# A change to a kernel

A Trainium2 kernel in raw Bass. Each change is traced through the code before it is run; then its result is given, and at the end why.

## The inputs

From the reference program:

~~~python
kernel_name = 'mk_cond_resid_d4_seqx_r4_557a2e'
~~~

The reference program's inputs, by name, type and shape:

~~~text
x: float32 [8, 256, 256]
itok_B_0_2: int32 [8]
fside_Bx8_0: float32 [8, 8]
condB_sharedgateprob: float32 [8]
itok_B_0_8: int32 [8]
itok_B_0_7: int32 [8]
L0_cond_expert_wi: float32 [4, 256, 1024]
L0_cond_expert_wo: float32 [4, 1024, 256]
L0_cond_share_wi: float32 [3, 256, 1024]
L0_cond_share_wo: float32 [3, 1024, 256]
L0_cond_gate_vecs: float32 [3, 4]
L0_cond_gate_w1: float32 [1024, 256]
L0_cond_gate_w2: float32 [256, 4]
L1_cond_Wg: float32 [8, 256, 1024]
L1_cond_Wu: float32 [8, 256, 1024]
L1_cond_Wd: float32 [8, 1024, 256]
L1_cond_Sg: float32 [256, 1024]
L1_cond_Su: float32 [256, 1024]
L1_cond_Sd: float32 [1024, 256]
L2_cond_W1: float32 [10, 256, 64]
L2_cond_b1: float32 [10, 64]
L2_cond_W2: float32 [10, 64, 256]
L2_cond_b2: float32 [10, 256]
L2_cond_gamma: float32 [10, 256]
L2_cond_beta: float32 [10, 256]
L3_cond_weight: float32 [8, 256, 256]
L3_cond_bias: float32 [8, 256]
~~~

## The kernel

This version passes the check below. Parts that the changes do not touch are left out, as marked.

~~~python
import concourse.bass as bass
from concourse import mybir
from contextlib import ExitStack
B, S, D, F = 8, 256, 256, 1024
P = 128
DT = D // P
FT = F // P
NB = 4
BLK = B * S // NB
NSH = 3
NE1 = 9
A2 = 64
# ... lines 13 to 16 left out
L0_STEPS = NJ * FT
L0_ALL = NB * L0_STEPS
EX_STEPS = 4 * FT
EX_CH = EX_STEPS // 2
SUMS = [0, 1, 0, 1, 0, 1, 0]
PLAIN0 = 4 + 4 * NSH
LAST_JOBS = [(0, BLK), (BLK, BLK), (2 * BLK, BLK), (3 * BLK, S), (3 * BLK + S, S)]
NS = NE1 - 1
PAIRS = FT // 2
NSS = NS * 2 * PAIRS
GU_AT = [0, 1, 3, 4]
D_AT = [2, 2, 5, 5]
L1_CH = 6
SLOT = 18 * 1024
TILES = [(0, 0), (1, 1), (1, 0), (0, 1)]
RING = [0, 1, 2, 0]
STAGES = ["x2a", "x2b", "up", "hid", "down", "res", "square", "scale", "var", "eps", "diag", "rstd",
# ... lines 34 to 43 stand in the diff
    q = (k + 1) // 2
    if k == 0 or (k % 2 == 1) != (q % 4 == 0):
        return None
    if first and q == 5 or last_block and q in (9, EX_CH):
        return None
    return q
def local_step(k):
    return FT * job_of_expert(k // FT) + k % FT
def stream_table():
    sh = lambda j, m, h: ("plain", 1 + 4 * j + 2 * h + m)
    t = [("plain", 0), sh(0, 0, 0), sh(0, 1, 0), sh(0, 0, 1), sh(0, 1, 1),
         sh(1, 0, 0), sh(1, 1, 0), sh(1, 0, 1), ("expert", 0), ("expert", 1), ("expert", 2), ("expert", 3), ("expert", 4), ("expert", 5),
# ... lines 56 to 64 left out
def build(nc, xT_d, sh_d, ex_d, l1_d, types_d, types_row_d, gvec_d, gw1_d, gw2_d, prob_d, sgate_d, w1_d, w2_d, b1_d, cols_d, w3_d, bias_d, ident_d, out_d):
# ... lines 66 to 81 left out
    W = place("weights", [P, 6, 2, FT * D], f32r)
# ... lines 83 to 86 left out
    xh = place("x_hi", [P, DT, B * S], f32r)
    xl = place("x_lo", [P, DT, B * S], f32r)
    acc = place("shared_sums", [P, NSH, DT, BLK], f32)
    gw1 = place("gate_w1", [P, 8, D], f32)
    hid = place("hidden", [P, 2, 2, BLK], f32r)
# ... lines 92 to 126 left out
    dnl = [place(f"last_down{s}", [P, 2, 2, D], f32r, over="weights", skip=(48 + 4 * s) * K1) for s in range(PAIRS)]
    ostage = place("out_stage", [P, 2, 4, D], f32, over="weights", skip=8 * K1)
    w3 = [place(f"l3_w{b}", [P, 2, DT * D], f32r, over="weights", skip=(4 * b if b < 2 else 64 + 4 * (b - 2)) * K1)
          for b in range(B)]
    w2 = [place(f"l2_w2_{b}", [A2, 2, D], f32r, over=where_in, skip=2 * K1 * at)
          for b, (where_in, at) in enumerate([("hidden", 2), ("hidden", 3), ("expert_in", 2), ("expert_in", 3),
                                              ("weights", 46), ("weights", 47), ("expert_out", 2), ("expert_out", 3)])]
    biasb = place("l3_bias", [P, B, D], f32, over="shared_sums")
    diag = place("rstd_diag", [P, 4, P], f32, over="shared_sums", skip=4 * B * D)
    ident = place("ident", [P, P], f32, over="shared_sums", skip=4 * B * D + 16 * P)
    small = 4 * B * D + 20 * P
    cols = place("l2_cols", [P, B, 6], f32, over="shared_sums", skip=small)
    b1 = place("l2_b1", [A2, B], f32, over="shared_sums", skip=small + 192)
    var = place("variance", [P, 4], f32, over="shared_sums", skip=small + 224)
    rstd = place("rstd", [P, 4], f32, over="shared_sums", skip=small + 256)
# ... lines 142 to 151 left out
    with ctx:
        def bank(name, n):
            return ctx.enter_context(nc.psum_tensor(name, [P, n, 512], f32))
        def sem(name):
            return ctx.enter_context(nc.semaphore(name))
        up_ps = bank("up", 4)
        sums = [bank("sum0", 2), bank("sum1", 2)]
        unit_ps = [sums[0], sums[0], sums[0], up_ps[:, 2:4], sums[0]]
        raw_full = [sem(f"raw_full{i}") for i in range(RAW)]
        warm = sem("warm")
        const_full, gw1_full = sem("const_full"), sem("gw1_full")
        idx_full = sem("idx_full")
        consts = sem("consts")
        softp = sem("softp")
        softe = sem("softe")
        w_hi, w_lo = sem("w_hi"), sem("w_lo")
        exin_hi, exin_lo = sem("exin_hi"), sem("exin_lo")
        exout_hi, exout_lo = sem("exout_hi"), sem("exout_lo")
        up_done, down_done = sem("up_done"), sem("down_done")
        hid_hi, hid_lo = sem("hid_hi"), sem("hid_lo")
        sum_taken = sem("sum_taken")
        silu_done, gated_done = sem("silu_done"), sem("gated_done")
        gate_part, gate_up, gate_prod, gate_logits = sem("gate_part"), sem("gate_up"), sem("gate_prod"), sem("gate_logits")
        gate_shift, gate_exp = sem("gate_shift"), sem("gate_exp")
        x_mixed, x_hi, x_lo = sem("x_mixed"), sem("x_hi_done"), sem("x_lo_done")
        chain = sem("dve_chain")
        small_full = sem("small_full")
        x2_done, x2_hi, x2_lo = sem("x2_done"), sem("x2_hi"), sem("x2_lo")
        ident_full, w3_added = sem("ident_full"), sem("w3_added")
        w2_centered, b2_sum, b2_done = sem("w2_centered"), sem("b2_sum"), sem("b2_done")
        l2_up, l2_hid, l2_down = sem("l2_up"), sem("l2_hid"), sem("l2_down")
        var_done = sem("var_done")
        centered, sq_low, sq_high = sem("centered"), sem("sq_low"), sem("sq_high")
# ... lines 185 to 190 stand in the diff
        c_done = [sem("gate_tiles"), sem("up_tiles")]
        sil_done, gat_done, hi_done, lo_done = sem("silu_tiles"), sem("gated_tiles"), sem("tile_hi"), sem("tile_lo")
        w_sum, xt_sum, xt_hi, xt_lo = sem("w_sums"), sem("x_sums"), sem("x_sums_hi"), sem("x_sums_lo")
        out_ready, stored = sem("out_ready"), [sem("stored0"), sem("stored1")]
        def ss_of(e, j, s):
            return (2 * e + j) * PAIRS + s
        def x_block_of(j, i):
            return slice((2 * j + i) * BLK, (2 * j + i + 1) * BLK)
        def gate_ps(tb):
            return sums[0 if isinstance(tb, int) and tb == NB else 1]
        def ex_slot(n):
            return slice(n // 2 % 2 * S, (n // 2 % 2 + 1) * S)
        def last_steps(step, hooks):
            for T in range(40):
                job = T // FT
                step(T, *LAST_JOBS[job])
                for h in hooks.get(T, []):
                    h()
        def placed(stages):
# ... lines 210 to 216 stand in the diff
            return b + 3
# ... lines 218 to 223 stand in the diff
        def raw_fill(key):
            return 16 * (AT[key] // RAW + 1)
        def late_fill(b):
            key = ("plain", PLAIN0 + L1_CH * NE1 + b)
            before = sum(1 for bb in range(b) if raw_slot(("plain", PLAIN0 + L1_CH * NE1 + bb)) == raw_slot(key))
            return raw_fill(key) + 32 * (before + 1)
        SMALL = 5
        late_small = 3 * B
        @block.sync
        def _(sp):
            def chunk_free(key, more=0):
                c = AT[key] - RAW
# ... lines 236 to 265 left out
            for kind, n in STREAM[:EX_CH + PLAIN0]:
# ... lines 267 to 273 left out
                elif n == 0 or n > 4 * NSH:
# ... lines 275 to 290 left out
            sp.wait_ge(a_done[1], 4 * NSS)
            sp.dma_start(ident[:], ident_d).then_inc(ident_full, 16)
            for b in range(B):
# ... lines 294 to 299 left out
                sp.dma_start(cols[:, b], cols_d[langs[b]]).then_inc(small_full, 16)
                sp.dma_start(b1[:, b:b + 1], b1_d[langs[b]]).then_inc(small_full, 16)
                sp.dma_start(biasb[:, b], bias_d[subjs[b]].to_broadcast([P, D])).then_inc(small_full, 16)
            for i in range(len(LAST_JOBS)):
                _, _, t, c, n = unit(i)
                for part in range(2):
                    h = n // 2
                    sp.wait_ge(out_ready, 2 * i + part + 1)
                    sp.dma_start(out_d[t + part * h:t + (part + 1) * h].rearrange("(q p) n -> p q n", p=P),
                                 ostage[:, i % 2, (c + part * h) // P:(c + (part + 1) * h) // P]).then_inc(stored[i % 2], 16)
            sp.wait_ge(stored[0], 96)
            sp.wait_ge(stored[1], 64)
        @block.tensor
        def _(pe):
# ... lines 314 to 356 left out
            def l0_down(tb, n, first):
# ... lines 358 to 371 left out
                if job[0] == "shared":
                    N = BLK
# ... lines 374 to 376 left out
                else:
                    N = S
# ... lines 379 to 409 left out
            def pair_down(k, d):
                e, j, s = k // (2 * PAIRS), k // PAIRS % 2, k % PAIRS
                f, to = TILES[d]
                pe.wait_ge(lo_done, 4 * k + d + 1)
                if j == 0:
                    pe.wait_ge(w_lo, PLAIN0 + L1_CH * e + D_AT[s] + 1)
                if s == 0 and d < 2:
                    pe.wait_ge(sum_taken, NB * NJ + 2 * (2 * e + j) - 1 + to)
                    if k == 0 and to:
                        pe.wait_ge(gate_shift, NB)
                for m in range(DT):
                    c = slice(m * P, (m + 1) * P)
                    last = product(sums[1 - to][:, m, :], dn[s][:, 0, f, c], dn[s][:, 1, f, c], hi[:, d], lo[:, d],
                                   s == 0 and d < 2, s == PAIRS - 1 and d >= 2)
                last.then_inc(d_done, 1)
# ... lines 425 to 430 left out
            def pair_up(e, j, s):
                k = ss_of(e, j, s)
                t0, t1 = x_block_of(j, 0), x_block_of(j, 1)
                r11, r21, r22 = (xh[:, 0, t0], xl[:, 0, t0]), (xh[:, 1, t0], xl[:, 1, t0]), (xh[:, 1, t1], xl[:, 1, t1])
                x1, x2, x3, x4 = ((xt[j][:, 0, i], xt[j][:, 1, i]) for i in range(4))
                A, Bk = (up_ps[:, 0], up_ps[:, 2]), (up_ps[:, 1], up_ps[:, 3])
                def first_products(m):
                    if k == 0:
                        pe.wait_ge(hid_lo, L0_ALL - 3 + 2 * m)
                    else:
                        pe.wait_ge((sil_done, gat_done)[m], 4 * k)
                    block_product(A[m], s, m, 0, r11, True).then_inc(a_done[m], 1)
                    if k == 0:
                        pe.wait_ge(hid_lo, L0_ALL - 2 + 2 * m)
                    else:
                        pe.wait_ge(c_done[m], 3 * k)
                    block_product(Bk[m], s, m, 1, r21, True).then_inc(b_done[m], 1)
                def second_products(m):
                    pe.wait_ge(q_done[m], 3 * k + 1)
                    block_product(A[m], s, m, 4, x2, False).then_inc(a_done[m], 1)
                    pe.wait_ge(c_done[m], 3 * k + 1)
                    block_product(Bk[m], s, m, 5, x3, True).then_inc(b_done[m], 1)
                def third_products(m):
                    pe.wait_ge(q_done[m], 3 * k + 2)
                    block_product(A[m], s, m, 3, x1, False).then_inc(a_done[m], 1)
                    pe.wait_ge(q_done[m], 3 * k + 3)
                    block_product(Bk[m], s, m, 2, x4, False).then_inc(b_done[m], 1)
                def fourth_product(m):
                    pe.wait_ge(c_done[m], 3 * k + 2)
                    block_product(A[m], s, m, 6, r22, False).then_inc(a_done[m], 1)
                def earlier(d):
                    if k:
                        pair_down(k - 1, d)
# ... lines 464 to 482 left out
                earlier(2)
                if fresh:
                    pe.wait_ge(xt_lo, 4 * j + 4)
                third_products(0)
                third_products(1)
                if k == 0:
                    gate_first(NB)
                earlier(3)
                if fresh:
                    pe.wait_ge(x_lo, 2 * j + 2)
                fourth_product(0)
# ... lines 494 to 507 stand in the diff
                        c = slice(b * P, (b + 1) * P)
                        last = product(ps, gul[f // 2][:, 0, m, c], gul[f // 2][:, 1, m, c],
                                       xh[:, dt, tok:tok + N], xl[:, dt, tok:tok + N], dt == 0, dt == DT - 1)
                last.then_inc(up_done, 1)
            def last_down(n, N):
                pe.wait_ge(hid_lo, L0_ALL + n + 1)
                job, f = n // FT, n % FT
                if f == 0:
                    if job:
                        pe.wait_ge(x2_done, DT * job)
                    else:
                        pe.wait_ge(sum_taken, NB * NJ + 4 * NS - 1)
                if n < FT and n % 2 == 0:
                    pe.wait_ge(w_lo, PLAIN0 + L1_CH * NS + D_AT[n // 2] + 1)
                for dt in range(DT):
                    c = slice(dt * P, (dt + 1) * P)
                    last = product(sums[1][:, dt, 0:N], dnl[f // 2][:, 0, f % 2, c], dnl[f // 2][:, 1, f % 2, c],
                                   hi[:, f % 2, 0:N], lo[:, f % 2, 0:N], f == 0, f == FT - 1)
                last.then_inc(down_done, 1)
            def b2_stage():
                pe.wait_ge(small_full, 16 * late_small)
                pe.wait_ge(sum_taken, NB * NJ + 4 * NS)
                pe.matmul(unit_ps[0][:, 1, 0:DT * B], ones[:], cols[:, :, 0:DT], start=True, stop=True).then_inc(b2_sum, 1)
            def l2_up_stage(i):
                b0, nb, t0, c0, n = unit(i)
                pe.wait_ge(w_lo, PLAIN0 + L1_CH * NE1 + b0 + nb)
                if i in (1, 2):
                    pe.wait_ge(out_ready, 2 * i)
                if i == 4:
                    pe.wait_ge(out_ready, 6)
                for b in range(b0, b0 + nb):
                    t, c = slice(b * S, (b + 1) * S), slice(b % 2 * S, (b % 2 + 1) * S)
                    for dt in range(DT):
                        m = slice(dt * A2, (dt + 1) * A2)
                        if b == b0:
                            pe.wait_ge(x2_lo, DT * i + dt + 1)
                        last = product(unit_ps[i][0:A2, 0, c], w1r[:, b, 0, m], w1r[:, b, 1, m],
                                       xh[:, dt, t], xl[:, dt, t], dt == 0, dt == DT - 1)
                last.then_inc(l2_up, 1)
            def l2_down_stage(i):
                b0, nb, t0, c0, n = unit(i)
                if i == 0:
                    pe.wait_ge(b2_done, 1)
                for m in (1, 0):
                    if m == 0:
                        pe.wait_ge(l2_hid, i + 1)
                    for dt in range(DT):
                        for part in (xh, xl):
                            pe.matmul(unit_ps[i][:, m, c0:c0 + n], minus_mean[:], part[:, dt, t0:t0 + n],
                                      start=dt == 0 and part is xh, stop=False, skip_group_check=True)
                for b in range(b0, b0 + nb):
                    c = slice(b % 2 * S, (b % 2 + 1) * S)
                    for m in range(DT):
                        out, k = unit_ps[i][:, m, c], slice(m * P, (m + 1) * P)
                        pe.matmul(out, w2[b][:, 0, k], u[:, 0, c], start=False, stop=False, skip_group_check=True)
                        pe.matmul(out, w2[b][:, 0, k], u[:, 1, c], start=False, stop=False, skip_group_check=True)
                        last = pe.matmul(out, w2[b][:, 1, k], u[:, 0, c], start=False, stop=True, skip_group_check=True)
                last.then_inc(l2_down, 1)
            def var_stage(i):
                b0, nb, t0, c0, n = unit(i)
                pe.wait_ge(sq_low, i + 1)
                pe.wait_ge(sq_high, i + 1)
                for q in range(c0 // P, (c0 + n) // P):
# ... lines 571 to 574 left out
            def rstd_stage(i):
                b0, nb, t0, c0, n = unit(i)
                pe.wait_ge(diag_done, i + 1)
                pe.matmul(unit_ps[i][:, 1, c0:c0 + n], ones[:],
                          diag[:, c0 // P:(c0 + n) // P].rearrange("p q n -> p (q n)"),
                          start=True, stop=True).then_inc(rstd_bc, 1)
            def l3_stage(i, part):
                b0, nb, t0, c0, n = unit(i)
                half = n // P // 2
                for q in range(c0 // P + part * half, c0 // P + (part + 1) * half):
                    b = b0 + (q - c0 // P) // 2
                    t = slice(t0 - c0 + q * P, t0 - c0 + (q + 1) * P)
                    out = unit_ps[i][:, part, q % half * D:(q % half + 1) * D]
                    for dt in range(DT):
                        c = slice(dt * D, (dt + 1) * D)
                        if q == c0 // P:
                            pe.wait_ge(x3_lo, DT * i + dt + 1)
                        pe.matmul(out, xh[:, dt, t], w3[b][:, 0, c], start=dt == 0, stop=False)
# ... lines 593 to 598 stand in the diff
            l0_block(NB - 1)
            for e in range(NS):
                for j in range(2):
# ... lines 602 to 614 stand in the diff
            for T in range(40, 60):
                if T < 42:
                    last_down(T - 2, S)
                for h in hooks.get(T, []):
                    h()
        @block.scalar
        def _(act):
            A = nc.scalar.activation
            def plain_hi(o, dst, more=0, fills=0):
                key = ("plain", o)
                act.wait_ge(raw_full[raw_slot(key)], raw_fill(key) + fills)
                src = raw[:, raw_slot(key)]
                if len(dst.shape) == 3:
                    src = src.rearrange("p (d n) -> p d n", d=DT)
                A(dst, src, ACT.Copy).then_inc(w_hi, 1)
# ... lines 630 to 632 left out
            def x_hi0(o):
                tb = 0 if o == 0 else o - 4 * NSH
                plain_hi(o, xh[:, :, tb * BLK:(tb + 1) * BLK])
            def expert_hi(ring, part, s, q, tb, loop):
# ... lines 637 to 640 left out
                A(ring[:, q % 2, 0], raw[:, raw_slot(key), part * 512:(part + 1) * 512], ACT.Copy).then_inc(s, 1)
            def exout_hook(q, tb, loop):
                if q > 1:
                    act.wait_ge(down_done, L0_STEPS * tb + local_step(2 * q - 3) + 1)
                elif not (isinstance(tb, int) and tb == 0):
                    act.wait_ge(down_done, L0_STEPS * tb)
                expert_hi(exout, 1, exout_hi, q, tb, loop)
            def mixed_hi(tb):
                act.wait_ge(x_mixed, tb)
                p = (tb - 1) * BLK
                sl = slice(p, p + BLK) if isinstance(tb, int) else bass.ds(p, BLK)
                A(xh[:, :, sl], x[:, :, sl], ACT.Copy).then_inc(x_hi, 1)
            def gate_exps(tb):
                act.wait_ge(gate_shift, tb)
                A(gexp[:].rearrange("p b c -> p (b c)"), gexp[:].rearrange("p b c -> p (b c)"), ACT.Exp).then_inc(gate_exp, 1)
            def l0_block(tb, hooks, first=False, last_block=False):
                loop = not isinstance(tb, int)
                for n in range(L0_STEPS):
                    kind, j = L0_JOBS[n // FT]
                    N = BLK if kind == "shared" else S
                    step = L0_STEPS * tb + n
                    act.wait_ge(up_done, step + 1)
                    if kind == "expert" and n % FT >= 2:
                        act.wait_ge(down_done, step - 3)
                    elif not (first and n < 2):
                        act.wait_ge(down_done, step - 1)
                    c = slice(0, BLK) if kind == "shared" else ex_slot(n)
                    A(hid[:, n % 2, 0, c], up_ps[:, n % 4, 0:N], ACT.Relu).then_inc(hid_hi, 1)
                    k = FT * j + n % FT
# ... lines 670 to 682 left out
            A(mhalf[:], mhalf[:], ACT.Copy).then_inc(warm, 1)
            def vec_exp():
                act.wait_ge(softp, 1)
                A(gp[:], gp[:], ACT.Exp, scale=10.0).then_inc(softe, 1)
# ... lines 687 to 700 left out
            def xt_hi_part(j, i):
                act.wait_ge(xt_sum, 4 * j + i + 1)
                A(xt[j][:, 0, i], xs[j][:, i], ACT.Copy).then_inc(xt_hi, 1)
            def raw_pairs(o, lo_b, hi_b):
                return raw[:, raw_slot(("plain", o))].rearrange("p (m n) -> p m n", m=2)[:, :, lo_b * P:hi_b * P]
            def gate_up_hi(e, s):
# ... lines 707 to 710 left out
                A(gu[s][:, 0, :, 3 * P:7 * P], ws[s][:, :, 3 * P:7 * P], ACT.Copy).then_inc(w_hi, 1)
# ... lines 712 to 720 left out
            def last_gate_up_hi(s):
# ... lines 722 to 726 left out
                A(gul[s][:, 0], raw_pairs(o, 0, 4), ACT.Copy).then_inc(w_hi, 1)
# ... lines 728 to 741 left out
            def copied(m, out, ps):
                A(out, ps, ACT.Copy).then_inc(q_done[m], 1)
            def silu(k, i, src):
                A(cg[:, RING[i]], src, ACT.Silu).then_inc(sil_done, 1)
            def tile_hi(k, i):
                act.wait_ge(gat_done, 4 * k + i + 1)
                if k:
                    act.wait_ge(d_done, 4 * (k - 1) + i + 1)
                A(hi[:, i], cu[:, i], ACT.Copy).then_inc(hi_done, 1)
# ... lines 751 to 757 left out
            def pair_tiles(e, j, s):
                k = ss_of(e, j, s)
                act.wait_ge(a_done[0], 4 * k + 1)
                if k:
                    act.wait_ge(gat_done, 4 * k)
# ... lines 763 to 769 left out
                act.wait_ge(c_done[0], 3 * k + 1)
# ... lines 771 to 775 left out
                copied(0, cg[:, 1], up_ps[:, 1])
# ... lines 777 to 779 left out
                copied(1, cu[:, 2], up_ps[:, 2])
                act.wait_ge(b_done[1], 3 * k + 2)
                copied(1, cu[:, 1], up_ps[:, 3])
# ... lines 783 to 785 left out
                act.wait_ge(c_done[0], 3 * k + 2)
                silu(k, 1, cg[:, 1])
                act.wait_ge(c_done[0], 3 * k + 3)
# ... lines 789 to 796 left out
                silu(k, 3, up_ps[:, 0])
# ... lines 798 to 802 left out
            tile_hi(NSS - 1, 3)
            def last_tile(n, N):
                f = n % FT
                act.wait_ge(up_done, L0_ALL + n + 1)
                if n >= 2:
                    act.wait_ge(gated_done, n - 1)
                A(cg[:, f % 2, 0:N], up_ps[:, f % 2, 0:N], ACT.Silu).then_inc(silu_done, 1)
                act.wait_ge(gated_done, n + 1)
                if n >= 2:
                    act.wait_ge(down_done, L0_ALL + n - 1)
                else:
                    act.wait_ge(d_done, 4 * (NSS - 1) + n + 1)
                A(hi[:, f % 2, 0:N], cu[:, f % 2, 0:N], ACT.Copy).then_inc(hid_hi, 1)
            def late_hi(b):
# ... lines 817 to 819 left out
                act.wait_ge(d_done, 4 * NSS)
                A(w3[b][:, 0], raw[:, s, 0:512], ACT.Copy)
                A(w1r[:, b, 0], raw[:, s, 512:640], ACT.Copy)
                act.wait_ge(w2_centered, b + 1)
                A(w2[b][:, 0], raw[0:A2, s, 640:896], ACT.Copy).then_inc(w_hi, 1)
            def unit_hi(ready, done, i, dt):
                b0, nb, t0, c0, n = unit(i)
                act.wait_ge(ready, DT * i + dt + 1)
                A(xh[:, dt, t0:t0 + n], x[:, dt, t0:t0 + n], ACT.Copy).then_inc(done, 1)
            def scale_stage(i):
                b0, nb, t0, c0, n = unit(i)
                act.wait_ge(sq_low, i + 1)
                act.wait_ge(sq_high, i + 1)
                for b in range(b0, b0 + nb):
                    c = slice(b % 2 * S, (b % 2 + 1) * S)
# ... lines 835 to 842 stand in the diff
            hooks[0] = [lambda: last_gate_up_hi(2)]
            hooks[1] = [lambda: last_gate_up_hi(3)]
            hooks[2] = [lambda: last_down_hi(2)]
            last_steps(lambda T, tok, N: last_tile(T, N), hooks)
            for T in range(40, 60):
                for h in hooks.get(T, []):
                    h()
        @block.gpsimd
        def _(pool):
            def lo_part(dst, src, hi):
                return nc.gpsimd.tensor_tensor(dst, src, hi.bitcast(f32), ALU.subtract)
            def expert_lo(q, tb, loop):
# ... lines 855 to 858 left out
            def mixed_lo(tb):
                pool.wait_ge(x_hi, tb)
                p = (tb - 1) * BLK
                sl = slice(p, p + BLK) if isinstance(tb, int) else bass.ds(p, BLK)
                lo_part(xl[:, :, sl], x[:, :, sl], xh[:, :, sl]).then_inc(x_lo, 1)
# ... lines 864 to 875 left out
            def x_sums(j):
                a, b = x_block_of(j, 0), x_block_of(j, 1)
                x1, x2, x3, x4 = (xs[j][:, i] for i in range(4))
                G(x1, x[:, 0, b], x[:, 0, a], ALU.subtract).then_inc(xt_sum, 1)
                pool.wait_ge(xt_sum, 4 * j + 1)
                G(x2, x[:, 1, b], x1, ALU.subtract).then_inc(xt_sum, 1)
                G(x3, x[:, 1, b], x[:, 0, b], ALU.subtract).then_inc(xt_sum, 1)
                pool.wait_ge(xt_sum, 4 * j + 2)
                G(x4, x[:, 1, a], x2, ALU.subtract).then_inc(xt_sum, 1)
# ... lines 885 to 888 left out
            def weight_sums(e, s):
# ... lines 890 to 900 left out
                G(s1, l21, l22, ALU.add).then_inc(w_sum, 1)
                pool.wait_ge(w_sum, base + 1)
                G(s2, s1, l11, ALU.subtract).then_inc(w_sum, 1)
                G(s3, l11, l21, ALU.subtract).then_inc(w_sum, 1)
                pool.wait_ge(w_sum, base + 2)
                G(s4, l12, s2, ALU.subtract).then_inc(w_sum, 1)
# ... lines 907 to 931 left out
            pool.wait_ge(up_done, L0_STEPS * (NB - 1) + FT)
# ... lines 933 to 977 left out
            for i in range(len(LAST_JOBS)):
                b0, nb, t0, c0, n = unit(i)
                q = slice(c0 // P, (c0 + n) // P)
                c = slice(c0, c0 + n)
                pool.wait_ge(centered, DT * i + 1)
                nc.gpsimd.tensor_tensor(sq[:, 0, c], y[:, 0, c], y[:, 0, c], ALU.mult).then_inc(sq_low, 1)
                pool.wait_ge(var_eps, i + 1)
                nc.gpsimd.tensor_tensor(rstd[:, q], var[:, q], mhalf[:, q], ALU.pow).then_inc(rstd_done, 1)
        @block.vector
        def _(dve):
# ... lines 988 to 993 left out
            def plain_lo(o, dst, hi, more=0):
# ... lines 995 to 999 left out
                V.tensor_tensor(dst, src, hi.bitcast(f32), ALU.subtract).then_inc(w_lo, 1)
# ... lines 1001 to 1009 left out
            def constants():
# ... lines 1011 to 1013 left out
                V.tensor_tensor(gp[:], gvec[:], gmax[:].rearrange("p (t o) -> p t o", o=1).to_broadcast([P, 3, 4]),
                                ALU.subtract).then_inc(softp, 1)
# ... lines 1016 to 1037 left out
            def l0_take(tb, jj):
                kind, j = L0_JOBS[jj]
                pair = sums[SUMS[jj]]
                dve.wait_ge(down_done, L0_STEPS * tb + FT * (jj + 1))
# ... lines 1042 to 1051 left out
                if s == 0:
                    V.tensor_scalar(ex, pair[:, :, 0:S], w, None, ALU.mult).then_inc(sum_taken, 1)
                else:
                    V.scalar_tensor_tensor(ex, pair[:, :, 0:S], w, ex, ALU.mult, ALU.add).then_inc(sum_taken, 1)
# ... lines 1056 to 1082 left out
            def gate_shifted(tb):
# ... lines 1084 to 1086 left out
                V.tensor_tensor(gexp[:], lg, glmax[:].rearrange("p (b o) -> p b o", o=1).to_broadcast([P, 2, 4]),
                                ALU.subtract).then_inc(gate_shift, 1)
# ... lines 1089 to 1129 left out
            def l0_block(tb, hooks={}, first=False, last_block=False):
                loop = not isinstance(tb, int)
                for n in range(L0_STEPS):
                    jj = n // FT
                    kind, j = L0_JOBS[jj]
                    N = BLK if kind == "shared" else S
# ... lines 1136 to 1139 left out
                    V.scalar_tensor_tensor(hid[:, n % 2, 1, c], up_ps[:, n % 4, 0:N], 0.0,
                                           hid[:, n % 2, 0, c].bitcast(f32), ALU.max, ALU.subtract).then_inc(hid_lo, 1)
# ... lines 1142 to 1156 left out
            def expert_lo(q, tb, loop):
# ... lines 1158 to 1160 left out
                V.tensor_tensor(exout[:, q % 2, 1], raw[:, s, 512:1024], exout[:, q % 2, 0].bitcast(f32),
                                ALU.subtract).then_inc(exout_lo, 1)
# ... lines 1163 to 1172 left out
            c0 = n_chain[0]
# ... lines 1174 to 1188 left out
            def added(m, i, ps):
                t = (cg[:, RING[i]], cu[:, i])[m]
                V.tensor_tensor(t, ps, t, ALU.add).then_inc(c_done[m], 1)
            def gated_tile(k, i, up):
                dve.wait_ge(sil_done, 4 * k + i + 1)
                V.tensor_tensor(cu[:, i], up, cg[:, RING[i]], ALU.mult).then_inc(gat_done, 1)
            def tile_lo(k, i):
                dve.wait_ge(hi_done, 4 * k + i + 1)
                V.tensor_tensor(lo[:, i], cu[:, i], hi[:, i].bitcast(f32), ALU.subtract).then_inc(lo_done, 1)
            def pair_tiles(e, j, s):
# ... lines 1199 to 1214 left out
                dve.wait_ge(c_done[1], 3 * k + 1)
# ... lines 1216 to 1226 left out
                for m in range(2):
                    dve.wait_ge(a_done[m], 4 * k + 3)
                    dve.wait_ge(q_done[m], 3 * k + 3)
                    added(m, 1, up_ps[:, 2 * m])
                    dve.wait_ge(b_done[m], 3 * k + 3)
                    added(m, 2, up_ps[:, 2 * m + 1])
                dve.wait_ge(c_done[1], 3 * k + 2)
                gated_tile(k, 1, cu[:, 1])
                dve.wait_ge(c_done[1], 3 * k + 3)
# ... lines 1236 to 1241 left out
                gated_tile(k, 3, up_ps[:, 2])
# ... lines 1243 to 1256 left out
            tile_lo(NSS - 1, 2)
            tile_lo(NSS - 1, 3)
            def last_take(job, tok, N):
                e = NE1 - 1
                dve.wait_ge(down_done, L0_ALL + FT * (job + 1))
                for dt in range(DT):
                    for h in range(N // S):
                        xb = x[:, dt, tok + h * S:tok + (h + 1) * S]
                        b = tok // S + h
                        last = V.scalar_tensor_tensor(xb, sums[1][:, dt, h * S:(h + 1) * S],
                                                      coef[:, e, b:b + 1], xb, ALU.mult, ALU.add)
                    last.then_inc(x2_done, 1)
            def last_tile(n, N):
                f = n % FT
                uu = up_ps[:, 2 + f % 2, :] if N == BLK else up_ps[:, f % 2, S:2 * S]
                dve.wait_ge(silu_done, n + 1)
                if n == 0:
                    dve.wait_ge(lo_done, 4 * NSS)
                V.tensor_tensor(cu[:, f % 2, 0:N], uu, cg[:, f % 2, 0:N], ALU.mult).then_inc(gated_done, 1)
# ... lines 1276 to 1286 stand in the diff
                w = raw[0:A2, s, 640:896]
                linked(V.tensor_reduce(w2s[:], w, AX.X, ALU.add))
                V.scalar_tensor_tensor(w, w2s[:].to_broadcast([A2, D]), -1.0 / D, w, ALU.mult,
                                       ALU.add).then_inc(w2_centered, 1)
            def center_b2():
                V.tensor_scalar(minus_mean[:], ones[:], -1.0 / D, None, ALU.mult)
                dve.wait_ge(b2_sum, 1)
                linked(V.tensor_reduce(b2s[:], unit_ps[0][:, 1, 0:DT * B].rearrange("p (b t) -> p b t", t=DT), AX.X, ALU.add))
                V.scalar_tensor_tensor(b2c[:], b2s[:].rearrange("p (b t) -> p b t", t=1).to_broadcast([P, B, DT]),
                                       -1.0 / D, cols[:, :, 0:DT], ALU.mult, ALU.add).then_inc(b2_done, 1)
            def late_lo(b):
                o = PLAIN0 + L1_CH * NE1 + b
# ... lines 1299 to 1301 left out
                V.tensor_tensor(w3[b][:, 1], raw[:, s, 0:512], w3[b][:, 0].bitcast(f32), ALU.subtract)
                V.tensor_tensor(w1r[:, b, 1], raw[:, s, 512:640], w1r[:, b, 0].bitcast(f32), ALU.subtract)
                V.tensor_tensor(w2[b][:, 1], raw[0:A2, s, 640:896], w2[b][:, 0].bitcast(f32),
                                ALU.subtract).then_inc(w_lo, 1)
            def unit_lo(ready, done, i, dt):
                b0, nb, t0, c0, n = unit(i)
                dve.wait_ge(ready, DT * i + dt + 1)
                V.tensor_tensor(xl[:, dt, t0:t0 + n], x[:, dt, t0:t0 + n], xh[:, dt, t0:t0 + n].bitcast(f32),
                                ALU.subtract).then_inc(done, 1)
            def hid_stage(i):
                b0, nb, t0, c0, n = unit(i)
                dve.wait_ge(l2_up, i + 1)
                for b in range(b0, b0 + nb):
                    c = slice(b % 2 * S, (b % 2 + 1) * S)
                    last = V.tensor_scalar(ru[:, c], unit_ps[i][0:A2, 0, c], b1[:, b:b + 1], 0.0, ALU.add, ALU.max)
                linked(last)
                c = slice(c0, c0 + n)
                linked(V.tensor_copy(u[:, 0, c], ru[:, c]))
                V.tensor_tensor(u[:, 1, c], ru[:, c], u[:, 0, c].bitcast(f32), ALU.subtract).then_inc(l2_hid, 1)
            def res_stage(i):
                b0, nb, t0, c0, n = unit(i)
# ... lines 1323 to 1325 left out
                for dt in range(DT):
                    for b in range(b0, b0 + nb):
                        c = slice(b % 2 * S, (b % 2 + 1) * S)
                        last = V.scalar_tensor_tensor(y[:, dt, c], unit_ps[i][:, dt, c], b2c[:, b, dt:dt + 1],
                                                      x[:, dt, b * S:(b + 1) * S], ALU.add, ALU.add)
                    last.then_inc(centered, 1)
            def square_stage(i):
                b0, nb, t0, c0, n = unit(i)
                c = slice(c0, c0 + n)
                dve.wait_ge(centered, DT * (i + 1))
                V.tensor_tensor(sq[:, 1, c], y[:, 1, c], y[:, 1, c], ALU.mult).then_inc(sq_high, 1)
            def eps_stage(i):
                b0, nb, t0, c0, n = unit(i)
                dve.wait_ge(var_done, i + 1)
                qs = slice(c0 // P, (c0 + n) // P)
                V.tensor_scalar(var[:, qs], unit_ps[i][:, 1, qs], 1.0 / D, 1e-5, ALU.mult, ALU.add).then_inc(var_eps, 1)
            def diag_stage(i):
                b0, nb, t0, c0, n = unit(i)
                dve.wait_ge(rstd_done, i + 1)
                for q in range(c0 // P, (c0 + n) // P):
                    last = V.tensor_scalar(diag[:, q], ident[:], rstd[:, q:q + 1], None, ALU.mult)
                last.then_inc(diag_done, 1)
            def norm_stage(i):
                b0, nb, t0, c0, n = unit(i)
                c = slice(c0, c0 + n)
                dve.wait_ge(y_scaled, i + 1)
                dve.wait_ge(rstd_bc, i + 1)
                for dt in range(DT):
                    V.tensor_tensor(y[:, dt, c], unit_ps[i][:, 1, c], y[:, dt, c], ALU.mult).then_inc(normed, 1)
            def add_stage(i):
                b0, nb, t0, c0, n = unit(i)
                for dt in range(DT):
                    dve.wait_ge(normed, DT * i + dt + 1)
                    for b in range(b0, b0 + nb):
                        c = slice(b % 2 * S, (b % 2 + 1) * S)
# ... lines 1361 to 1366 stand in the diff
                q = c0 // P + part * half
                b = b0 + (q - c0 // P) // 2
                dve.wait_ge(l3_done, 2 * i + part + 1)
                if i >= 2 and not part:
                    dve.wait_ge(stored[i % 2], 32 * (i // 2))
                V.tensor_tensor(ostage[:, i % 2, q:q + half],
                                unit_ps[i][:, part, 0:half * D].rearrange("p (q n) -> p q n", q=half),
                                biasb[:, b:b + 1].to_broadcast([P, half, D]), ALU.add).then_inc(out_ready, 1)
            hooks = placed({"x2a": lambda i: unit_lo(x2_hi, x2_lo, i, 0), "x2b": lambda i: unit_lo(x2_hi, x2_lo, i, 1),
# ... lines 1376 to 1382 stand in the diff
            hooks.setdefault(10, []).insert(0, center_b2)
            last_steps(lambda T, tok, N: last_tile(T, N), hooks)
            for T in range(40, 60):
                if T == 42:
                    last_take(4, *LAST_JOBS[4])
                for h in hooks.get(T, []):
                    h()
def kernel(**inputs):
    import numpy as np
    import concourse.bacc as bacc
    from concourse import mybir
    from concourse.bass_utils import run_bass_kernel_spmd
    v = {k: np.asarray(a) for k, a in inputs.items()}
    def by_rows(w):
        n = w.shape[0]
        return w.reshape(n, DT, P, FT, P).transpose(0, 2, 3, 1, 4).reshape(n, P, FT * D)
    def by_hidden(w):
        n = w.shape[0]
        return w.reshape(n, FT, P, D).transpose(0, 2, 1, 3).reshape(n, P, FT * D)
# ... lines 1402 to 1412 left out
    both = np.stack([gates, ups], axis=3).transpose(0, 2, 1, 3, 4, 5).reshape(NE1, PAIRS, P, CH)
    downs = cat("L1_cond_Wd", "L1_cond_Sd").reshape(NE1, 2, 4, P, D).transpose(0, 1, 3, 2, 4).reshape(NE1, 2, P, CH)
    l1 = np.stack([both[:, 0], both[:, 1], downs[:, 0], both[:, 2], both[:, 3], downs[:, 1]], axis=1).reshape(-1, P, CH)
    col = lambda a: a.reshape(-1, DT, P).transpose(0, 2, 1)
    arrays = {
# ... lines 1418 to 1422 left out
        "gw1": v["L0_cond_gate_w1"].reshape(8, P, D).transpose(1, 0, 2),
# ... lines 1424 to 1429 left out
        "cols": np.concatenate([col(v["L2_cond_b2"]), col(v["L2_cond_gamma"]), col(v["L2_cond_beta"])], axis=2),
        "w3": v["L3_cond_weight"].transpose(0, 2, 1).reshape(-1, DT, P, D).transpose(0, 2, 1, 3).reshape(-1, P, DT * D),
# ... lines 1432 to 1438 left out
    out = nc.dram_tensor("out", (B * S, D), mybir.dt.float32, kind="ExternalOutput").ap()
    build(nc, ap["xT"], ap["shared"], ap["experts"], ap["l1"], ap["types"], ap["types_row"], ap["gvec"], ap["gw1"],
          ap["gw2"], ap["prob"], ap["sgate"], ap["w1"], ap["w2"], ap["b1"], ap["cols"], ap["w3"],
# ... lines 1442 to 1444 left out
~~~

## The check

Each version is built for the chip and then run in the instruction-level simulator with its race detector on. The run must end, and the outputs must be finite and agree with the reference within bounds. A version can fail by a data race, a semaphore race, a deadlock, NaN or inf, wrong values, a read of memory that it has not written, or a refusal by the build. The simulator fills memory that was never written with NaN and refuses most reads of bytes that still belong to an earlier tile.

## Change 1, to the kernel above

~~~diff
--- before.py
+++ after.py
@@ -34,10 +34,12 @@
           "norm", "add", "x3a", "x3b", "l3a", "outa", "l3b", "outb"]
 WHEN = [dict(zip(STAGES, at)) for at in (
     (10, 10, 11, 11, 12, 12, 12, 13, 13, 13, 13, 14, 14, 15, 15, 15, 16, 16, 17, 18),
-    (18, 18, 19, 19, 20, 20, 20, 21, 21, 21, 21, 22, 22, 23, 23, 23, 24, 25, 25, 26),
+    (18, 18, 19, 19, 20, 20, 20, 21, 21, 21, 21, 22, 22, 22, 23, 23, 24, 25, 25, 26),
     (26, 27, 28, 28, 30, 30, 30, 31, 32, 32, 32, 34, 34, 35, 36, 36, 37, 37, 38, 38),
-    (34, 34, 35, 36, 37, 37, 38, 38, 40, 40, 43, 44, 45, 48, 49, 49, 50, 52, 53, 56),
-    (42, 42, 43, 44, 45, 46, 47, 49, 48, 49, 51, 52, 53, 54, 55, 55, 56, 56, 57, 57))]
+    (34, 34, 35, 36, 37, 37, 37, 37, 38, 38, 39, 39, 39, 40, 43, 43, 46, 48, 46, 48))]
+WHEN += [{"x2a": 42, "x2b": 42, "up": 43, "hid": 44, "down": 45, "res": 46, "square": 46, "var": 47, "eps": 49,
+          "beta": 40, "part": 44, "split": 47, "scaled": 48, "biased": 49, "final": 50}]
+STAGES += ["beta", "part", "split", "scaled", "biased", "final"]
 def job_of_expert(j):
     return [i for i, (kind, n) in enumerate(L0_JOBS) if kind == "expert" and n == j][0]
 def exout_at(k, first, last_block):
@@ -185,6 +187,8 @@
         var_eps, rstd_done, diag_done, rstd_bc = sem("var_eps"), sem("rstd_done"), sem("diag_done"), sem("rstd_bc")
         y_scaled, normed, x3_done = sem("y_scaled"), sem("normed"), sem("x3_done")
         x3_hi, x3_lo, l3_done = sem("x3_hi"), sem("x3_lo"), sem("l3_done")
+        beta_hi, beta_lo, split_hi, split_lo = sem("beta_hi"), sem("beta_lo"), sem("split_hi"), sem("split_lo")
+        part_done, scaled_done, biased = sem("part_done"), sem("scaled_done"), sem("biased")
         a_done, b_done = [sem("gate_a"), sem("up_a")], [sem("gate_b"), sem("up_b")]
         d_done = sem("down_pair")
         q_done = [sem("gate_copied"), sem("up_copied")]
@@ -210,7 +214,7 @@
             hooks = {}
             for name in STAGES:
                 for u in range(len(WHEN)):
-                    if name in stages:
+                    if name in stages and name in WHEN[u]:
                         hooks.setdefault(WHEN[u][name], []).append((u, STAGES.index(name), stages[name]))
             return {T: [lambda f=f, u=u: f(u) for u, _, f in sorted(v, key=lambda c: c[:2])] for T, v in hooks.items()}
         def late_step(b):
@@ -218,6 +222,10 @@
         def unit(u):
             t, n = LAST_JOBS[u]
             return t // S, n // S, t, t % BLK, n
+        END = len(LAST_JOBS) - 1
+        END_B = B - 1
+        beta_at, split_at = slice(S, S + P), slice(0, S)
+        scaled_ps = [up_ps[:, 1, 0:D], sums[1][:, 0, 0:D]]
         block = ctx.enter_context(nc.Block())
         def raw_slot(key):
             return AT[key] % RAW
@@ -494,14 +502,15 @@
                 fourth_product(1)
             def last_up(n, tok, N):
                 f = n % FT
-                if n < 2:
-                    pe.wait_ge((sil_done, c_done[0])[n], (4, 3)[n] * NSS)
-                    pe.wait_ge((gat_done, c_done[1])[n], (4, 3)[n] * NSS)
-                else:
+                if n >= 2:
                     pe.wait_ge(gated_done, n - 1)
                 if n < FT and n % 2 == 0:
                     pe.wait_ge(w_lo, PLAIN0 + L1_CH * NS + GU_AT[n // 2] + 1)
                 for m in range(2):
+                    if n == 0:
+                        pe.wait_ge((sil_done, gat_done)[m], 4 * NSS)
+                    if n == 1:
+                        pe.wait_ge(c_done[m], 3 * NSS)
                     ps = up_ps[:, 2 * m + f % 2, :] if N == BLK else up_ps[:, f % 2, m * S:(m + 1) * S]
                     for dt in range(DT):
                         b = (0, 1, 3, 2)[f % 2 * 2 + dt]
@@ -593,6 +602,44 @@
                         pe.matmul(out, xh[:, dt, t], w3[b][:, 1, c], start=False, stop=False)
                         last = pe.matmul(out, xl[:, dt, t], w3[b][:, 0, c], start=False, stop=dt == DT - 1)
                 last.then_inc(l3_done, 1)
+            def beta_part(i):
+                pe.wait_ge(gated_done, 5 * FT - 1)
+                for dt in range(DT):
+                    pe.wait_ge(beta_hi, dt + 1)
+                    pe.wait_ge(beta_lo, dt + 1)
+                for q in range(2):
+                    out = up_ps[:, 0, q * D:(q + 1) * D]
+                    for dt in range(DT):
+                        c = slice(dt * D, (dt + 1) * D)
+                        bh, bl = xh[:, dt, beta_at], xl[:, dt, beta_at]
+                        pe.matmul(out, bh, w3[END_B][:, 0, c], start=dt == 0, stop=False, skip_group_check=True)
+                        pe.matmul(out, bh, w3[END_B][:, 1, c], start=False, stop=False, skip_group_check=True)
+                        pe.matmul(out, bl, w3[END_B][:, 0, c], start=False, stop=False, skip_group_check=True)
+            def x_part(i):
+                b0, nb, t0, c0, n = unit(i)
+                for q in range(2):
+                    out, t = up_ps[:, 0, q * D:(q + 1) * D], slice(t0 + q * P, t0 + (q + 1) * P)
+                    for dt in range(DT):
+                        c = slice(dt * D, (dt + 1) * D)
+                        pe.matmul(out, xh[:, dt, t], w3[b0][:, 0, c], start=False, stop=False, skip_group_check=True)
+                        pe.matmul(out, xh[:, dt, t], w3[b0][:, 1, c], start=False, stop=False, skip_group_check=True)
+                        last = pe.matmul(out, xl[:, dt, t], w3[b0][:, 0, c], start=False, stop=dt == DT - 1,
+                                         skip_group_check=True)
+                last.then_inc(part_done, 1)
+            def scaled_part(i):
+                b0, nb, t0, c0, n = unit(i)
+                pe.wait_ge(gated_done, 5 * FT)
+                for q in range(2):
+                    out, t = scaled_ps[q], slice(q * P, (q + 1) * P)
+                    for dt in range(DT):
+                        c = slice(dt * D, (dt + 1) * D)
+                        if q == 0:
+                            pe.wait_ge(split_hi, dt + 1)
+                            pe.wait_ge(split_lo, dt + 1)
+                        pe.matmul(out, xh[:, dt, t], w3[b0][:, 0, c], start=dt == 0, stop=False)
+                        pe.matmul(out, xh[:, dt, t], w3[b0][:, 1, c], start=False, stop=False)
+                        last = pe.matmul(out, xl[:, dt, t], w3[b0][:, 0, c], start=False, stop=dt == DT - 1)
+                    last.then_inc(scaled_done, 1)
             l0_block(0, first=True)
             with pe.Fori(1, NB - 1) as tb:
                 l0_block(tb)
@@ -602,13 +649,18 @@
                     for s in range(PAIRS):
                         pair_up(e, j, s)
             hooks = placed({"up": l2_up_stage, "down": l2_down_stage, "var": var_stage,
-                            "rstd": rstd_stage, "l3a": lambda i: l3_stage(i, 0), "l3b": lambda i: l3_stage(i, 1)})
+                            "rstd": rstd_stage, "l3a": lambda i: l3_stage(i, 0), "l3b": lambda i: l3_stage(i, 1),
+                            "beta": beta_part, "part": x_part, "scaled": scaled_part})
             hooks.setdefault(10, []).insert(0, b2_stage)
             def last_step(T, tok, N):
+                if T == 0:
+                    pair_down(NSS - 1, 0)
                 last_up(T, tok, N)
-                if T < 2:
-                    pair_down(NSS - 1, 2 * T)
-                    pair_down(NSS - 1, 2 * T + 1)
+                if T == 0:
+                    pair_down(NSS - 1, 1)
+                elif T == 1:
+                    pair_down(NSS - 1, 2)
+                    pair_down(NSS - 1, 3)
                 else:
                     last_down(T - 2, LAST_JOBS[(T - 2) // FT][1])
             last_steps(last_step, hooks)
@@ -835,8 +887,18 @@
                     for dt in range(DT):
                         last = A(y[:, dt, c], y[:, dt, c], ACT.Copy, scale=cols[:, b, 2 + dt:3 + dt])
                 last.then_inc(y_scaled, 1)
+            def beta_hi_part(i):
+                act.wait_ge(l3_done, 2)
+                for dt in range(DT):
+                    A(xh[:, dt, beta_at], cols[:, END_B, 4 + dt:5 + dt].to_broadcast([P, P]), ACT.Copy).then_inc(beta_hi, 1)
+            def split_hi_part(i):
+                b0, nb, t0, c0, n = unit(i)
+                for dt in range(DT):
+                    act.wait_ge(centered, DT * i + dt + 1)
+                    A(xh[:, dt, split_at], y[:, dt, c0:c0 + n], ACT.Copy,
+                      scale=cols[:, b0, 2 + dt:3 + dt]).then_inc(split_hi, 1)
             hooks = placed({"x2a": lambda i: unit_hi(x2_done, x2_hi, i, 0), "x2b": lambda i: unit_hi(x2_done, x2_hi, i, 1),
-                            "scale": scale_stage,
+                            "scale": scale_stage, "beta": beta_hi_part, "split": split_hi_part,
                             "x3a": lambda i: unit_hi(x3_done, x3_hi, i, 0), "x3b": lambda i: unit_hi(x3_done, x3_hi, i, 1)})
             for b in range(B):
                 hooks.setdefault(late_step(b), []).insert(0, lambda b=b: late_hi(b))
@@ -1276,11 +1338,11 @@
                 if n == 1:
                     pair_take(NSS - 1, 0)
                     pair_take(NSS - 1, 1)
-                if f == 1 and n > 1:
-                    last_take(n // FT - 1, *LAST_JOBS[n // FT - 1])
                 dve.wait_ge(hid_hi, L0_ALL + n + 1)
                 V.tensor_tensor(lo[:, f % 2, 0:N], cu[:, f % 2, 0:N], hi[:, f % 2, 0:N].bitcast(f32),
                                 ALU.subtract).then_inc(hid_lo, 1)
+                if f == 0 and n:
+                    last_take(n // FT - 1, *LAST_JOBS[n // FT - 1])
             def center_w2(b):
                 s = raw_slot(("plain", PLAIN0 + L1_CH * NE1 + b))
                 dve.wait_ge(raw_full[s], late_fill(b))
@@ -1361,6 +1423,33 @@
                         xb = x[:, dt, b * S:(b + 1) * S]
                         last = V.scalar_tensor_tensor(xb, xb, cols[:, b, 4 + dt:5 + dt], y[:, dt, c], ALU.add, ALU.add)
                     last.then_inc(x3_done, 1)
+            def beta_lo_part(i):
+                dve.wait_ge(l3_done, 2)
+                for dt in range(DT):
+                    dve.wait_ge(beta_hi, dt + 1)
+                    V.tensor_tensor(xl[:, dt, beta_at], cols[:, END_B, 4 + dt:5 + dt].to_broadcast([P, P]),
+                                    xh[:, dt, beta_at].bitcast(f32), ALU.subtract).then_inc(beta_lo, 1)
+            def split_lo_part(i):
+                b0, nb, t0, c0, n = unit(i)
+                for dt in range(DT):
+                    dve.wait_ge(split_hi, dt + 1)
+                    V.scalar_tensor_tensor(xl[:, dt, split_at], y[:, dt, c0:c0 + n], cols[:, b0, 2 + dt:3 + dt],
+                                           xh[:, dt, split_at].bitcast(f32), ALU.mult, ALU.subtract).then_inc(split_lo, 1)
+            def biased_stage(i):
+                b0, nb, t0, c0, n = unit(i)
+                dve.wait_ge(part_done, 1)
+                dve.wait_ge(stored[i % 2], 32 * (i // 2))
+                V.tensor_tensor(ostage[:, i % 2, c0 // P:c0 // P + 2], up_ps[:, 0].rearrange("p (q n) -> p q n", q=2),
+                                biasb[:, b0:b0 + 1].to_broadcast([P, 2, D]), ALU.add).then_inc(biased, 1)
+            def final_stage(i):
+                b0, nb, t0, c0, n = unit(i)
+                dve.wait_ge(biased, 1)
+                dve.wait_ge(rstd_done, i + 1)
+                for part in range(2):
+                    q = c0 // P + part
+                    dve.wait_ge(scaled_done, part + 1)
+                    V.scalar_tensor_tensor(ostage[:, i % 2, q], scaled_ps[part], rstd[:, q:q + 1],
+                                           ostage[:, i % 2, q], ALU.mult, ALU.add).then_inc(out_ready, 1)
             def out_stage(i, part):
                 b0, nb, t0, c0, n = unit(i)
                 half = n // P // 2
@@ -1376,7 +1465,8 @@
                             "hid": hid_stage, "res": res_stage, "square": square_stage, "eps": eps_stage,
                             "diag": diag_stage, "norm": norm_stage, "add": add_stage,
                             "x3a": lambda i: unit_lo(x3_hi, x3_lo, i, 0), "x3b": lambda i: unit_lo(x3_hi, x3_lo, i, 1),
-                            "outa": lambda i: out_stage(i, 0), "outb": lambda i: out_stage(i, 1)})
+                            "outa": lambda i: out_stage(i, 0), "outb": lambda i: out_stage(i, 1),
+                            "beta": beta_lo_part, "split": split_lo_part, "biased": biased_stage, "final": final_stage})
             for b in range(B):
                 hooks.setdefault(late_step(b), []).insert(0, lambda b=b: late_lo(b))
                 hooks.setdefault(late_step(b) - 1, []).append(lambda b=b: center_w2(b))
~~~

### Trace

1. Hunks in order.
- `WHEN`: unit 1 `add` moves to 22, unit 3 is retimed, and unit 4 becomes a dict with `beta`, `part`, `split`, `scaled`, `biased`, `final`.
- Seven new semaphores.
- `placed` skips names that a unit lacks.
- New names: `beta_at` (columns 256:384), `split_at` (0:256), `scaled_ps` (`up_ps` bank 1, `sums[1]` bank 0).
- `last_up`: waits for n<2 go inside the `m` loop.
- PE gains `beta_part` and `x_part` (`up_ps` bank 0) and `scaled_part`; the last `pair_down` calls are respread.
- ACT gains `beta_hi_part` and `split_hi_part`.
- DVE `last_take` moves to f==0, after the `lo` write.
- DVE gains `beta_lo_part`, `split_lo_part`, `biased_stage`, `final_stage`.

2. `last_up` waits. For n=0, m=0 writes bank 0, last read by `silu(k, 3, up_ps[:, 0])`, and waits `sil_done` 4*NSS. m=1 writes bank 2, last read by `gated_tile(k, 3, up_ps[:, 2])`, and waits `gat_done` 4*NSS. For n=1, banks 1 and 3 were last read by `added(m, 2, up_ps[:, 2 * m + 1])`, and each waits `c_done[m]` 3*NSS. Each bank keeps the wait of its own reader.

3. Does moving `pair_down(NSS-1, 0)` ahead of `last_up(0)` block? It waits `lo_done` 4(NSS-1)+1. That needs `hi_done` and `gat_done` of the same tile, none of which needs `last_up`. The `d_done` order stays 0,1,2,3, and ACT's `last_tile(0)` wait of 4(NSS-1)+1 is met. `pair_take` at n=1 comes after d=2 and d=3 at T=1. Nothing circular.

4. `last_take` at n=8: DVE has already raised `hid_lo`, then waits `down_done` L0_ALL+8, which is `last_down(7)` at T=9. `last_up(9)` before it needs `gated_done` 8, already given. `last_down(8)` at T=10 then waits `x2_done` 2, which this take raises. At n=16, 24, 32 the PE hooks of that step need only earlier DVE work: at T=24, `l3a` of unit 1 needs `x3_lo` from DVE step 23; at T=32, `var` of unit 2 needs the square from step 30. No cycle. `last_take(4)` still runs at T=42.

5. Unit 1 `add` at 22 follows `norm` at 22 on DVE and waits `normed`. Unit 3: up 35, hid 36, down/res/square/scale 37, var/eps 38, diag/rstd/norm 39, add 40, x3 43, l3 46, out 48. Its banks are 2 and 3, while jobs 3 and 4 use banks 0 and 1. Its `y` columns are overwritten at 37, behind a wait for `x3_done`, which unit 2's `add` at 35 raises. Each producer stands at an earlier T, or earlier in the same T's dependency order.

6. `beta_part` at T=40: is bank 0 free? n=38 has f%2=0 and is the last user; its `gated_done` value is 39, and `5 * FT - 1` is 39. Are the xh/xl columns 256:384 free? They are unit 0 tokens, and both writers wait `l3_done` 2, which unit 0's second part raises. Is `w3[7]` written? `late_step(7)` returns 10, so ACT and DVE split it near T=10; the DVE increment on `beta_lo` at T=40 stands behind `late_lo(7)` on DVE's FIFO queue. `cols`: `l3_done` 2 comes after `b2_stage`, which waits `small_full`.

7. The accumulation itself. D=256, so q=0 writes columns 0:256 and q=1 columns 256:512 of `up_ps[:, 0]`: 2 x 1 KiB, one 2 KiB bank, all 128 partitions. Both use `start=dt == 0`. By hand:
- q=0, dt=0, first matmul, start: the bank's bits clear, then bits 0:256 are set; five more matmuls add.
- q=1, dt=0, first matmul, start: the bank's bits clear again, 0:256 included; then 256:512 are set. The data in 0:256 stays.
- After q=1: bits 0:256 clear, bits 256:512 set.

The Trainium skill's PSUM page says a `first_mm` matmul clears the written-bits of the whole 2 KiB bank in the quadrants it writes, and that a later matmul without it overwrites where the bit is clear.

8. `x_part` at T=44: does any start or reseed come between? T=41 is `last_down(39)` into `sums[1]`; T=43 is `l2_up_stage(4)` into `sums[0]`. Nothing touches `up_ps` bank 0. Then q=0, dt=0 runs `pe.matmul(out, xh[:, dt, t], w3[b0][:, 0, c], start=False, ...)` with bits clear: it overwrites columns 0:256 and the beta partial sum is lost. The remaining five matmuls add to x·W3 only. For q=1 the bits are set, so beta·W3 survives. `skip_group_check=True` silences the group check.

9. Could the same pattern be harmless elsewhere? In `l3_stage`, each q group gets all its matmuls before the next starts, so nothing accumulates after the clear. In `l2_down_stage`, one start covers the full n columns of bank m. Only the new pair returns to a half after the other half's start.

10. Does beta reach q=0 another way? Unit 4 has no `add` entry in `WHEN`, so `x + beta` is never formed. `biased_stage` adds only `biasb`, and `final_stage` adds scaled times rstd. So rows 1792:1920 of the output lack beta·W3. The values stay finite. The beta inputs are not printed; the fault vanishes only if `L2_cond_beta` is zero for that language.

11. `scaled_part`: bank 1 is free at `gated_done` 40. `sums[1]` bank 0 was read by `last_take(4)`, which precedes `split_hi` through `x2_done` and `centered`. Its two groups lie in different banks. `split_hi` waits `centered` 9 and 10, `split_lo` waits `split_hi`, and `y` is not scaled for unit 4. Columns 0:256 are free by `l3_done` 2.

12. Finish: `biased_stage` waits `part_done` and `stored[0]` 64 (units 0 and 2). `final_stage` waits `biased`, `rstd_done` 5 and `scaled_done` 1 and 2. Then `out_ready` reaches 9 and 10 after unit 3's 7 and 8, in the order in which sync waits. The ends 96 and 64 still match. Each STT reads one PSUM tensor; the bias add likewise.

13. Weighing: orders and waits close, so no race or stall is expected on the printed lines. The certain fault is the second start in `up_ps` bank 0, which drops beta from 128 output rows whatever the schedule. The forecast is finite wrong values, short of certainty because the beta data and the bounds are not printed.

Verdict before the run: it gives wrong values (chance of passing: 12 in 100).

### Result

The version passed the check.

## Why change 1 passed

A near version failed with a data race:

~~~text
PsumBankConflict: PSUM bank conflict (core 0): DVE READ(up) and the earlier PE WRITE(up) both use PSUM bank 1, partitions 0-31, and nothing orders them: the earlier instruction is PE instruction #7945 and engine DVE is only synchronized with PE instructions through #7939.
Prior Instruction I-10689 :  PE Matmult out=[dt.float32@up_set+768:[[2048, 128], [1, 256]]] in=[dt.float32r@l3_w7_117_set+256:[[1024, 128], [1, 256]], dt.float32r@x_lo_55_set+2176:[[4096, 128], [1, 128]]] start_tensor_calc=False stop_tensor_calc=True tile_size=(128, 128) tile_position=(0, 0)  update:S[scaled_done]++1
[cut]
~~~

From that version to this one:

~~~diff
--- before.py
+++ after.py
@@ -226,4 +226,5 @@
         END_B = B - 1
         beta_at, split_at = slice(S, S + P), slice(0, S)
+        scaled_ps = [up_ps[:, 1, 0:D], sums[1][:, 0, 0:D]]
         block = ctx.enter_context(nc.Block())
         def raw_slot(key):
@@ -630,5 +631,5 @@
                 pe.wait_ge(gated_done, 5 * FT)
                 for q in range(2):
-                    out, t = up_ps[:, 1, q * D:(q + 1) * D], slice(q * P, (q + 1) * P)
+                    out, t = scaled_ps[q], slice(q * P, (q + 1) * P)
                     for dt in range(DT):
                         c = slice(dt * D, (dt + 1) * D)
@@ -1448,5 +1449,5 @@
                     q = c0 // P + part
                     dve.wait_ge(scaled_done, part + 1)
-                    V.scalar_tensor_tensor(ostage[:, i % 2, q], up_ps[:, 1, part * D:(part + 1) * D], rstd[:, q:q + 1],
+                    V.scalar_tensor_tensor(ostage[:, i % 2, q], scaled_ps[part], rstd[:, q:q + 1],
                                            ostage[:, i % 2, q], ALU.mult, ALU.add).then_inc(out_ready, 1)
             def out_stage(i, part):
~~~

The tightest place is `scaled_part` against `final_stage`. DVE starts part 0 at `scaled_done` 1, while PE may still write q=1. `scaled_ps = [up_ps[:, 1, 0:D], sums[1][:, 0, 0:D]]` puts the two halves in different banks, so that overlap is harmless.

In the near version both halves lay in `up_ps[:, 1]`. Its message shows PE #7945 writing `up_set+768`, which is 512 + 256: bank 1, q=1. Its operand `x_lo_55_set+2176` is 2048 + 128, so dt=1 and q=1. DVE was synchronized only through #7939, six matmuls earlier, the end of q=0. The reading instruction is not printed; it is likely part 0. The deciding rule, from the message and the skill's PSUM page, is that two engines need an order per bank and 32-partition quadrant, even at disjoint columns.

The new bank is also free: DVE's `last_take(4)` precedes its `centered` increments, which `split_hi` and then PE await. Bank 1 is covered by `pe.wait_ge(gated_done, 5 * FT)`.

The pass does not explain away `beta_part`'s second start in bank 0. By the skill's PSUM page it clears q=0's bits, and `x_part` then overwrites. Whether this simulator clears less, or the drawn beta makes the loss invisible, is not shown. The chip was not run.

The trace in hindsight. Step 13 went wrong as a forecast. Step 7 applied the skill's 2 KiB rule to `start=dt == 0` in `beta_part`, and step 8 concluded that `start=False` in `x_part` loses beta for q=0. That follows from the page and remains a chip risk in this passing version, not run there. The unchecked assumptions were that the simulator clears the same region and that the drawn beta is large enough to fail the check. Step 10 noted that beta is not printed, yet step 13 still called the fault certain on every schedule. The printed code does not settle either point; it supported a conditional finding only.

Step 11 reached the deciding separation, "Its two groups lie in different banks", but did not say that DVE reads part 0 while PE writes q=1. `dve.wait_ge(scaled_done, part + 1)` beside the per-q `last.then_inc(scaled_done, 1)` shows that overlap.

To carry over. When a consumer on another engine is released after each half of a PSUM result, check that the half still being written lies in another bank, and that the new bank's last reader is ordered before the write. Where two interleaved groups each use a start in one bank, keep the skill page's chip rule apart from a forecast of the simulator's values.
